# A change to a kernel

A Trainium2 kernel in raw Bass. Each change is traced through the code before it is run; then its result is given, and at the end why.

## The inputs

From the reference program:

~~~python
kernel_name = 'mk_xattn_ffn_d1_seqx_r8_8c0a59'
~~~

The reference program's inputs, by name, type and shape:

~~~text
x: float32 [32, 64, 128]
ctx_1024: float32 [32, 64, 128]
L0_xattn_Wq: float32 [128, 128]
L0_ffn_gate_W: float32 [128, 8]
L0_ffn_W1: float32 [8, 128, 256]
L0_ffn_b1: float32 [8, 256]
L0_ffn_W2: float32 [8, 256, 128]
L0_ffn_b2: float32 [8, 128]
~~~

## The kernel

This version passes the check below. Parts that the changes do not touch are left out, as marked.

~~~python
import concourse.bass as bass
from concourse import mybir
from contextlib import ExitStack
fp32 = mybir.dt.float32
fp16 = mybir.dt.float16
i32 = mybir.dt.int32
ALU = mybir.AluOpType
ACT = mybir.ActivationFunctionType
AX = mybir.AxisListType
class Chain:
    def __init__(self, engine, semaphore, base=0):
        self.engine, self.semaphore, self.base, self.count = engine, semaphore, base, 0
    def mark(self, instruction):
        instruction.then_inc(self.semaphore, 1)
        self.count += 1
    def wait(self):
        self.engine.wait_ge(self.semaphore, self.base + self.count)
    def link(self, instruction, meanwhile=None):
        self.mark(instruction)
        if meanwhile:
            meanwhile()
        self.wait()
def xattn_moe(nc, x, ctx, wq, gate_w, w1, b1, w2, b2, out):
    P = 128
    BATCH, SEQ, D = x.shape
    E, _, HID = w1.shape
    TOKENS = BATCH * SEQ
    TILES = TOKENS // P
    TG = 4
    GROUPS = TILES // TG
    GT = TG * P
    C = HID // P
# ... lines 33 to 35 left out
    SX, SW, SH = 16.0, 64.0, 16.0
# ... lines 37 to 39 left out
    Y_FREE = 2
    WARM_UP = 9
    PAIRS = E // 2
    NB2 = 3 * 32
    x_v = x.rearrange("b s d -> (b s) d").rearrange("(t p) d -> p t d", p=P)
    ctx_v = ctx.rearrange("b s d -> (b s) d").rearrange("(t p) d -> p t d", p=P)
# ... lines 46 to 53 left out
    with stack:
        def sb(name, shape, dt=fp32):
            return stack.enter_context(nc.sbuf_tensor(name, shape, dt))
        def bank(name):
            return stack.enter_context(nc.psum_tensor(name, [P, 512], fp32))
        def sem(name):
            return stack.enter_context(nc.semaphore(name))
        x_sb = sb("x_sb", [P, TILES, D])
        ctx_sb = sb("ctx_sb", [P, TILES, D])
# ... lines 63 to 66 left out
        w1_sb = sb("w1_sb", [P, E, HID])
        w2_sb = sb("w2_sb", [P, E, C, D])
# ... lines 69 to 72 left out
        half = sb("half", [P, TILES])
# ... lines 74 to 80 left out
        w1_hi = sb("w1_hi", [P, E, HID], fp16)
        w1_lo = sb("w1_lo", [P, E, HID], fp16)
        w2_hi = sb("w2_hi", [P, E, C, D], fp16)
# ... lines 84 to 88 left out
        mv = sb("mv", [P, TILES, 2])
        rstd = sb("rstd", [P, TILES])
        xT = sb("xT", [P, TG, P])
        ctxT = sb("ctxT", [P, TG, P])
        keysT = sb("keysT", [P, TG, P])
        values = sb("values", [P, TG, D])
# ... lines 95 to 106 left out
        logits = sb("logits", [P, TG, E])
# ... lines 108 to 113 left out
        above = sb("above", [P, TG, E])
        chosen = sb("chosen", [P, TG, E])
        sum_two = sb("sum_two", [P, TG])
# ... lines 117 to 123 stand in the diff
        x_lo = sb("x_lo", [P, GROUPS, GT], fp16)
        h = sb("h", [P, HB, GT])
        h_hi = sb("h_hi", [P, HB, GT], fp16)
        h_lo = sb("h_lo", [P, HB, GT], fp16)
        acc = sb("acc", [P, TILES, D])
        psA, psB, psC, psD = (bank(f"ps{c}") for c in "ABCD")
        psH = [bank(f"psH{i}") for i in range(2)]
        psY = [bank(f"psY{i}") for i in range(2)]
        LOOP_BANKS = {"xT": psA, "ctxT": psB, "keysT": psC, "values": psB, "scores": psA, "probsT": psB, "attn": psA,
# ... lines 133 to 145 stand in the diff
        warm_zero = sem("warm_zero")
        const_zero, const_ready = sem("const_zero"), sem("const_ready")
        prep_ps, gram_ps, gram_ready, wqT_ready = sem("prep_ps"), sem("gram_ps"), sem("gram_ready"), sem("wqT_ready")
        wq_c_ready, b1_ps = sem("wq_c_ready"), sem("b1_ps")
        b1_ready, small_hi, small_lo = sem("b1_ready"), sem("small_hi"), sem("small_lo")
        w1hi_ready, w1lo_ready = [sem(f"w1hi_ready{p}") for p in range(PAIRS)], sem("w1lo_ready")
        w2hi_ready, w2lo_ready = [sem(f"w2hi_ready{p}") for p in range(PAIRS)], sem("w2lo_ready")
        var_ready, rstd_ready = sem("var_ready"), sem("rstd_ready")
        xT_ps, xT_ready, ctxT_ps, ctxT_ready = sem("xT_ps"), sem("xT_ready"), sem("ctxT_ps"), sem("ctxT_ready")
        keysT_ps, keysT_ready, values_ps, values_ready = (
            sem("keysT_ps"), sem("keysT_ready"), sem("values_ps"), sem("values_ready"))
        scores_ps, neg_ready = sem("scores_ps"), sem("neg_ready")
        probs_ready, probsT_ps, probsT_ready = sem("probs_ready"), sem("probsT_ps"), sem("probsT_ready")
        attn_ps = sem("attn_ps")
        x1_ready, var2_ready, rstd2_ready = sem("x1_ready"), sem("var2_ready"), sem("rstd2_ready")
        xf_ready, xfT_ps, xhi_ready, xlo_ready = sem("xf_ready"), sem("xfT_ps"), sem("xhi_ready"), sem("xlo_ready")
        base_ready = sem("base_ready")
        logits_ps, below_ready, gate_exp_ready = sem("logits_ps"), sem("below_ready"), sem("gate_exp_ready")
        cat_ready, catT_ps, catT_ready, b2_ps, b2_added = (
            sem("cat_ready"), sem("catT_ps"), sem("catT_ready"), sem("b2_ps"), sem("b2_added"))
        z_ps, h_ready, hlo0_ready, hlo_ready = sem("z_ps"), sem("h_ready"), sem("hlo0_ready"), sem("hlo_ready")
        y_ps, y_used = sem("y_ps"), sem("y_used")
        dve_chain = sem("dve_chain")
# ... lines 169 to 181 stand in the diff
        def _(sp):
            sp.dma_start(x_sb[:, 0:TG, :], x_v[:, 0:TG, :]).then_inc(x_in[0], 16)
            sp.dma_start(ctx_sb[:, 0:TG, :], ctx_v[:, 0:TG, :]).then_inc(ctx_in[0], 16)
            def weights(p):
                e = slice(2 * p, 2 * p + 2)
                sp.dma_start(w1_sb[:, e, :], w1_v[:, e, :]).then_inc(w1_in[p], 16)
# ... lines 188 to 202 stand in the diff
            for g in range(0, GROUPS - 1):
                store(g)
            for t in range(0, TG, 2):
                i = (GROUPS - 1) * TG + t
                sp.wait_ge(y_used, Y_FREE + GROUPS * E - 1 + t + 2)
                sp.dma_start(out_v[:, i:i + 2, :], acc[:, i:i + 2, :]).then_inc(out_done, 16)
            sp.wait_ge(out_done, 16 * (GROUPS - 1 + TG // 2))
        @block.tensor
        def _(pe):
            def transposes(bank, src, ts, ready, wait=lambda t: None):
                for t in ts:
                    wait(t)
                    nc.tensor.transpose(tiles(bank)[:, t, :], src[:, t, :], ident[:, :]).then_inc(ready, 1)
            def x_transposes(a, ts, banks):
                transposes(banks["xT"], x_sb[:, bass.ts(a, TG), :], ts, xT_ps)
            def ctx_transposes(a, ts, banks):
                transposes(banks["ctxT"], ctx_sb[:, bass.ts(a, TG), :], ts, ctxT_ps)
            def key_product(a, ts, banks):
                pe.wait_ge(ctxT_ready, a * TG + ts[-1] + 1)
                cols = slice(ts[0] * P, (ts[-1] + 1) * P)
                nc.tensor.matmul(banks["keysT"][:, cols], gram[:, :], ctxT[:, ts[0]:ts[-1] + 1, :], start=True,
                                 stop=True).then_inc(keysT_ps, len(ts))
            def value_product(a, ts, banks):
                pe.wait_ge(ctxT_ready, a * TG + ts[-1] + 1)
                for t in ts:
                    nc.tensor.matmul(tiles(banks["values"])[:, t, :], ctxT[:, t, :], wqT[:, :], start=True,
                                     stop=True).then_inc(values_ps, 1)
            def score_product(a, ts, banks):
                pe.wait_ge(keysT_ready, a * TG + ts[-1] + 1)
                pe.wait_ge(xT_ready, a * TG + ts[-1] + 1)
                for t in ts:
                    nc.tensor.matmul(tiles(banks["scores"])[:, t, :], xT[:, t, :], keysT[:, t, :], start=True,
                                     stop=True).then_inc(scores_ps, 1)
            def probs_transposes(a, ts, banks):
                transposes(banks["probsT"], probs, ts, probsT_ps, lambda t: pe.wait_ge(probs_ready, a * TG + t + 1))
            def attention_product(a, ts, banks):
                pe.wait_ge(probsT_ready, a * TG + ts[-1] + 1)
                pe.wait_ge(values_ready, a * TG + ts[-1] + 1)
                for t in ts:
                    nc.tensor.matmul(tiles(banks["attn"])[:, t, :], probsT[:, t, :], values[:, t, :], start=True,
                                     stop=True).then_inc(attn_ps, 1)
            def xf_transposes(a, ts, banks):
                transposes(banks["xfT"], xf, ts, xfT_ps, lambda t: pe.wait_ge(xf_ready, a * TG + t + 1))
# ... lines 246 to 252 stand in the diff
                    last = nc.tensor.matmul(o, lo, gate_hi[:, :], start=False, stop=True)
                last.then_inc(logits_ps, 1)
            cat_ps = psD[0:NB2, 0:TG * P // 2].bitcast(fp16).rearrange("p (t n) -> p t n", n=P)
            def cat_transposes(g):
                pe.wait_ge(cat_ready, g + 1)
                for t in range(TG):
                    last = nc.tensor.transpose(cat_ps[:, t, :], weight_cat[:, t, :], ident16[:, :])
                last.then_inc(catT_ps, 1)
            def b2_product(g):
                pe.wait_ge(catT_ready, g + 1)
                for t in range(TG):
                    last = nc.tensor.matmul(tiles(psD)[:, t, :], weight_catT[:, t, :], b2_cat[:, :],
                                            start=True, stop=True)
                last.then_inc(b2_ps, 1)
            def hidden_product(g, e):
# ... lines 268 to 271 left out
                for c in range(C):
# ... lines 273 to 276 left out
                    if e == 0 and c == 0:
                        pe.wait_ge(xlo_ready, (g + 1) * TG)
                    nc.tensor.matmul(psH[c][:, :], w1_hi[:, e, w], x_lo[:, g, :], start=False,
                                     stop=True).then_inc(z_ps, 1)
            def output_product(g, e):
# ... lines 282 to 286 left out
                else:
                    pe.wait_ge(w2_in[e // 2], 16)
                pe.wait_ge(h_ready, (n + 1) * C)
                pe.wait_ge(y_used, n + 1)
                last_expert = n_is_last(g, e)
                def add_product(t, hidden, weights, start, stop):
                    o = LAST_BANKS[t][:, 0:D] if last_expert else tiles(psY[i])[:, t, :]
                    for c in range(C):
                        last = nc.tensor.matmul(o, hidden[:, C * i + c, t * P:(t + 1) * P], weights[:, e, c, :],
                                                start=start and c == 0, stop=stop and c == C - 1)
                    if stop and (last_expert or t == TG - 1):
                        last.then_inc(y_ps, 1)
                for t in range(TG):
# ... lines 300 to 302 left out
                    else:
                        add_product(t, h, w2_sb, True, True)
                if split:
                    pe.wait_ge(hlo_ready, splits(g, e))
# ... lines 307 to 335 stand in the diff
            pe.wait_ge(const_ready, 1)
            pe.wait_ge(wq_in, 16)
            nc.tensor.transpose(psB[:, 0:P], wq_sb[:, :], ident[:, :]).then_inc(prep_ps, 1)
            pe.wait_ge(x_in[0], 16)
# ... lines 340 to 342 left out
            nc.tensor.matmul(psD[:, 0:D], wq_sb[:, :], wq_c[:, :], start=True, stop=True).then_inc(gram_ps, 1)
            pe.wait_ge(ctx_in[0], 16)
# ... lines 345 to 351 left out
            for ts, banks in HALVES:
                score_product(0, ts, banks)
            for ts, banks in HALVES:
                probs_transposes(0, ts, banks)
            for ts, banks in HALVES:
# ... lines 357 to 366 stand in the diff
                tok = slice(ts[0] * P, (ts[-1] + 1) * P)
                for c in range(C):
                    w = slice(c * P, (c + 1) * P)
                    nc.tensor.matmul(psH[c][:, tok], w1_hi[:, 0, w], x_hi[:, 0, tok], start=True, stop=False)
                    nc.tensor.matmul(psH[c][:, tok], w1_hi[:, 0, w], x_lo[:, 0, tok], start=False, stop=False)
                    last = nc.tensor.matmul(psH[c][:, tok], w1_lo[:, 0, w], x_hi[:, 0, tok], start=False, stop=True)
                    if ts[-1] == TG - 1:
# ... lines 374 to 382 stand in the diff
                nc.scalar.activation(dst, src, ACT.Copy, scale=scale).then_inc(ready, 1)
            def evacuate(dst, bank, ps, ready, scale=1.0):
                def step(a, ts, banks):
                    act.wait_ge(ps, a * TG + ts[-1] + 1)
                    v = slice(ts[0], ts[-1] + 1)
                    nc.scalar.activation(dst[:, v, :], tiles(banks[bank])[:, v, :], ACT.Copy,
                                         scale=scale).then_inc(ready, len(ts))
                return step
            x_out = evacuate(xT, "xT", xT_ps, xT_ready)
            ctx_out = evacuate(ctxT, "ctxT", ctxT_ps, ctxT_ready)
            keys_out = evacuate(keysT, "keysT", keysT_ps, keysT_ready)
            values_out = evacuate(values, "values", values_ps, values_ready)
            probs_out = evacuate(probsT, "probsT", probsT_ps, probsT_ready)
            def softmax(a, ts, banks):
                for t in ts:
                    act.wait_ge(neg_ready, a * TG + t + 1)
                    nc.scalar.activation(probs[:, t, :], neg_s[:, t, :], ACT.Exp, bias=neg_max[:, t:t + 1],
                                         scale=-1.0, accum_out=row_sum[:, t:t + 1]).then_inc(probs_ready, 1)
            def x_hi_part(a, ts, banks):
                act.wait_ge(xfT_ps, a * TG + ts[-1] + 1)
                cols = slice(ts[0] * P, (ts[-1] + 1) * P)
                nc.scalar.activation(x_hi[:, a, cols], banks["xfT"][:, cols], ACT.Copy,
                                     scale=SX).then_inc(xhi_ready, len(ts))
            def gate_exps(a):
                act.wait_ge(below_ready, a + 1)
                nc.scalar.activation(gate_exp[:, :, :], below[:, :, :], ACT.Exp).then_inc(gate_exp_ready, 1)
            cat_ps = psD[0:NB2, 0:TG * P // 2].bitcast(fp16).rearrange("p (t n) -> p t n", n=P)
            def cat_out(g):
                act.wait_ge(catT_ps, g + 1)
                copy(weight_catT[:, :, :], cat_ps, catT_ready)
            def hidden_relu(g, e):
                n = g * E + e
                for c in range(C):
                    act.wait_ge(z_ps, n * C + c + 1)
                    scale = SH / (SX * SW) if is_split(g, e) else 1.0
                    bias = b1T[:, int(is_split(g, e)), e * C + c:e * C + c + 1]
                    if is_split(g, e):
# ... lines 420 to 441 stand in the diff
                copy(w1_hi[:, 2 * p:2 * p + 2, :], w1_sb[:, 2 * p:2 * p + 2, :], w1hi_ready[p], scale=SW)
            def w2_hi_part(p):
                act.wait_ge(w2_in[p], 16)
                copy(w2_hi[:, 2 * p:2 * p + 2, :, :], w2_sb[:, 2 * p:2 * p + 2, :, :], w2hi_ready[p], scale=SW)
# ... lines 446 to 453 left out
            for ts, banks in HALVES:
                keys_out(0, ts, banks)
            for ts, banks in HALVES:
                softmax(0, ts, banks)
            for ts, banks in HALVES:
                probs_out(0, ts, banks)
# ... lines 460 to 467 stand in the diff
            w1_hi_part(2)
            w2_hi_part(2)
            hidden_relu(0, 0)
# ... lines 471 to 479 stand in the diff
            nc.gpsimd.memset(ident16[:, :], 0.0).then_inc(const_zero, 1)
            nc.gpsimd.memset(mask[:, :], 0.0).then_inc(const_zero, 1)
# ... lines 482 to 494 left out
            nc.gpsimd.memset(half[:, :], -0.5).then_inc(const_ready, 1)
            nc.gpsimd.memset(weight_cat[:, :, :], 0.0).then_inc(const_ready, 1)
            nc.gpsimd.memset(b2_cat[:, :], 0.0).then_inc(const_ready, 1)
            pool.wait_ge(const_ready, 4)
            def attention_rstd(a, ts):
# ... lines 500 to 508 stand in the diff
                                        ALU.add).then_inc(base_ready, 1)
            def hidden_lo0(g, e):
                if is_split(g, e):
                    i = C * (e % 2)
# ... lines 513 to 544 stand in the diff
                return nc.vector.bn_stats(stats[:, t, :], x_sb[:, t, :])
            def mean_and_var(t0, t1, chain):
                for t in range(t0, t1):
                    last = nc.vector.bn_aggr(mv[:, t, :], stats[:, t, :])
                chain.link(last)
# ... lines 550 to 556 stand in the diff
                        scale=rstd[:, a * TG + t:a * TG + t + 1],
                        scalar=3e38, op0=ALU.add, op1=ALU.min,
                        accum_out=neg_max[:, t:t + 1]).then_inc(neg_ready, 1)
            def invert_sums(a, ts, chain):
                v = slice(ts[0], ts[-1] + 1)
                dve.wait_ge(probs_ready, a * TG + ts[-1] + 1)
                chain.mark(nc.vector.reciprocal(inv_sum[:, v], row_sum[:, v]))
            def residual(a, ts, banks):
                dve.wait_ge(attn_ps, a * TG + ts[-1] + 1)
                for t in ts:
                    last = nc.vector.scalar_tensor_tensor(
                        out=x1[:, t, :], in0=tiles(banks["attn"])[:, t, :], scalar=inv_sum[:, t:t + 1],
                        in1=x_sb[:, a * TG + t, :], op0=ALU.mult, op1=ALU.add)
                last.then_inc(x1_ready, len(ts))
            def second_stats(a, ts):
                dve.wait_ge(x1_ready, a * TG + ts[-1] + 1)
                for t in ts:
                    last = nc.vector.bn_stats(stats2[:, t, :], x1[:, t, :])
                return last
            def second_variance(a, ts, chain):
                v = slice(ts[0], ts[-1] + 1)
                for t in ts:
                    last = nc.vector.bn_aggr(mv2[:, t, :], stats2[:, t, :])
                chain.link(last)
                nc.vector.tensor_scalar(var2[:, v], mv2[:, v, 1], EPS, None, ALU.add).then_inc(var2_ready, len(ts))
            def residual_and_norm(a, ts, banks, chain):
                chain.wait()
                residual(a, ts, banks)
                chain.link(second_stats(a, ts))
                second_variance(a, ts, chain)
            def second_norm(a, ts):
                for t in ts:
                    dve.wait_ge(rstd2_ready, a * TG + t + 1)
                    nc.vector.tensor_scalar(xf[:, t, :], x1[:, t, :], mv2[:, t, 0:1], rstd2[:, t:t + 1],
                                            ALU.subtract, ALU.mult).then_inc(xf_ready, 1)
            def x_lo_part(a, ts, banks):
                dve.wait_ge(xhi_ready, a * TG + ts[-1] + 1)
                cols = slice(ts[0] * P, (ts[-1] + 1) * P)
                nc.vector.scalar_tensor_tensor(out=x_lo[:, a, cols], in0=banks["xfT"][:, cols], scalar=SX,
                                               in1=x_hi[:, a, cols], op0=ALU.mult,
                                               op1=ALU.subtract).then_inc(xlo_ready, len(ts))
            first, second = top8[:, :, 0], top8[:, :, 1]
# ... lines 599 to 605 stand in the diff
                chain.link(last)
                TT(below[:, :, :], logits[:, :, :], over(first, E), ALU.subtract).then_inc(below_ready, 1)
                TT(is_second[:, :, :], logits[:, :, :], over(second, E), ALU.is_equal)
                TT(one_above[:, :], first, second, ALU.is_gt)
                chain.link(TT(above[:, :, :], logits[:, :, :], over(second, E), ALU.is_gt))
            def gate_choice(a, chain, meanwhile):
# ... lines 612 to 620 left out
            def gate_weights(a, chain):
                dve.wait_ge(gate_exp_ready, a + 1)
                chain.link(TT(chosen[:, :, :], chosen[:, :, :], gate_exp[:, :, :], ALU.mult))
                nc.vector.reduce_sum(sum_two[:, :], chosen[:, :, :], axis=AX.X)
                chain.link(nc.vector.reduce_sum(sum_all[:, :], gate_exp[:, :, :], axis=AX.X))
                chain.link(nc.vector.scalar_tensor_tensor(out=sum_two[:, :], in0=sum_all[:, :], scalar=1e-8,
# ... lines 627 to 634 stand in the diff
                                               in1=weight_cat[:, :, 0:E], op0=ALU.mult,
                                               op1=ALU.subtract).then_inc(cat_ready, 1)
                dve.wait_ge(cat_ready, a + 1)
            def hidden_lo(g, e):
                if is_split(g, e):
                    i = C * (e % 2) + 1
                    dve.wait_ge(h_ready, (g * E + e + 1) * C)
                    nc.vector.tensor_tensor(h_lo[:, i, :], h[:, i, :], h_hi[:, i, :],
                                            ALU.subtract).then_inc(hlo_ready, 1)
            def add_expert(g, e):
# ... lines 645 to 648 left out
                else:
                    dve.wait_ge(y_used, Y_FREE + n)
                for t in range(TG):
                    o = acc[:, g * TG + t, :]
                    y = tiles(psY[e % 2])[:, t, :]
# ... lines 654 to 660 stand in the diff
                if not n_is_last(g, e):
                    last.then_inc(y_used, 1)
            def add_b2(g):
                dve.wait_ge(b2_ps, g + 1)
                dve.wait_ge(y_used, Y_FREE + g * E + 3)
                o = acc[:, bass.ts(g, TG), :]
# ... lines 667 to 692 stand in the diff
            dve.wait_ge(wq_in, 16)
            chain.link(nc.vector.bn_stats(wq_stats[:, :], wq_sb[:, :]))
            chain.link(nc.vector.bn_aggr(wq_mv[:, :], wq_stats[:, :]))
            nc.vector.tensor_scalar(wq_c[:, :], wq_sb[:, :], wq_mv[:, 0:1], None, ALU.subtract).then_inc(wq_c_ready, 1)
            dve.wait_ge(x_in[0], 16)
            for t in range(TG):
                last = row_stats(t)
            chain.link(last)
            mean_and_var(0, TG, chain)
            def first_values(ts, banks):
                v = slice(ts[0], ts[-1] + 1)
                dve.wait_ge(values_ps, ts[-1] + 1)
                nc.vector.tensor_copy(values[:, v, :], tiles(banks["values"])[:, v, :]).then_inc(values_ready, 2)
            def w1_lo_part(p):
                dve.wait_ge(w1hi_ready[p], 1)
                w = (slice(None), slice(2 * p, 2 * p + 2), slice(None))
                nc.vector.scalar_tensor_tensor(out=w1_lo[w], in0=w1_sb[w], scalar=SW, in1=w1_hi[w],
                                               op0=ALU.mult, op1=ALU.subtract).then_inc(w1lo_ready, 1)
            def w2_lo_part(p):
                dve.wait_ge(w2hi_ready[p], 1)
                w = (slice(None), slice(2 * p, 2 * p + 2), slice(None), slice(None))
                nc.vector.scalar_tensor_tensor(out=w2_lo[w], in0=w2_sb[w], scalar=SW, in1=w2_hi[w],
                                               op0=ALU.mult, op1=ALU.subtract).then_inc(w2lo_ready, 1)
            def small_parts():
# ... lines 717 to 720 left out
                for r in rows:
                    last = nc.vector.tensor_scalar(b2_cat[r, :], b2_rows[r, :], SW, None, ALU.mult)
                last.then_inc(small_hi, 1)
                dve.wait_ge(small_hi, 1)
                nc.vector.scalar_tensor_tensor(out=gate_lo[:, :], in0=gate_sb[:, :], scalar=SW, in1=gate_hi[:, :],
                                               op0=ALU.mult, op1=ALU.subtract)
# ... lines 727 to 737 stand in the diff
            w1_lo_part(0)
            small_parts()
            for ts, banks in HALVES:
                invert_sums(0, ts, chain)
            chain.wait()
            for ts, banks in HALVES:
                residual(0, ts, banks)
            for ts, banks in HALVES:
                chain.mark(second_stats(0, ts))
# ... lines 747 to 774 stand in the diff
    import numpy as _np
    import concourse.bacc as _bacc
# ... lines 777 to 790 left out
~~~

## The check

Each version is built for the chip and then run in the instruction-level simulator with its race detector on. The run must end, and the outputs must be finite and agree with the reference within bounds. A version can fail by a data race, a semaphore race, a deadlock, NaN or inf, wrong values, a read of memory that it has not written, or a refusal by the build. The simulator fills memory that was never written with NaN and refuses most reads of bytes that still belong to an earlier tile.

## Change 1, to the kernel above

~~~diff
--- before.py
+++ after.py
@@ -117,7 +117,7 @@
         sum_all = sb("sum_all", [P, TG])
         inv_two = sb("inv_two", [P, TG])
         weight = sb("weight", [P, TG, E])
-        weight_y = sb("weight_y", [P, TG, E])
+        weight_y = sb("weight_y", [P, 2, TG, E])
         weight_cat = sb("weight_cat", [P, TG, NB2], fp16)
         weight_catT = sb("weight_catT", [NB2, TG, P], fp16)
         x_hi = sb("x_hi", [P, GROUPS, GT], fp16)
@@ -133,13 +133,14 @@
                       "xfT": psB}
         HEAD_BANKS = [{"ctxT": p, "xT": q, "keysT": r, "values": p, "scores": q, "probsT": r, "attn": s, "xfT": s}
                       for p, q, r, s in ((psH[0], psH[1], psC, psD), (psY[0], psY[1], psA, psB))]
+        FIRST_BANKS = dict(LOOP_BANKS, ctxT=psC, keysT=psY[1], values=psC)
         LAST_BANKS = (psY[1], psA, psB, psC)
         ALL = range(TG)
         HALVES = list(zip((range(0, 2), range(2, 4)), HEAD_BANKS))
         def n_is_last(g, e):
             return isinstance(g, int) and g * E + e == GROUPS * E - 1
         wq_in, small_in = sem("wq_in"), sem("small_in")
-        x_in, ctx_in = [sem("x_in0"), sem("x_in_rest")], [sem("ctx_in0"), sem("ctx_in_rest")]
+        x_in, ctx_in = [sem("x_in0"), sem("x_in1"), sem("x_in_rest")], [sem("ctx_in0"), sem("ctx_in1"), sem("ctx_in_rest")]
         w1_in = [sem(f"w1_in{p}") for p in range(PAIRS)]
         w2_in = [sem(f"w2_in{p}") for p in range(PAIRS)]
         out_done = sem("out_done")
@@ -169,13 +170,19 @@
         block = stack.enter_context(nc.Block())
         def tiles(t):
             return t[:, :].rearrange("p (t n) -> p t n", n=P)
+        SLOTS = 2 * E
         CAT_T, B2_PRODUCT, B2_ADD = 3, 4, 5
-        X_T, KEYS, VALUES, SCORES, MAX, EXPS, PROBS_T, ATTN = 0, 1, 2, 2, 2, 3, 5, 7
-        RESIDUAL, NORM2, XF_T, X_LO, LOGITS, GATE_TOP = 7, 8, 11, 11, 14, 14
+        X_T, KEYS, VALUES, SCORES, PROBS_T, ATTN, XF_T, LOGITS = 11, 13, 14, 14, 19, 21, 25, 28
+        X_OUT, KEYS_OUT, VALUES_OUT, EXPS, PROBS_OUT, X_HI, GATE_EXP = 11, 13, 14, 15, 19, 25, 28
+        STATS, MAX, RESIDUAL, NORM2, X_LO, GATE_TOP, CHOICE, WEIGHTS = 8, 14, 21, 22, 25, 28, 29, 31
+        FIRST_RSTD, RSTD, BASE = 9, 21, 25
         def run(steps, slot):
-            for at, step in steps:
-                if at == slot:
-                    step()
+            for at, first, step in steps:
+                for a in range(first, GROUPS):
+                    if max(0, (a - 2) * SLOTS + at) == slot:
+                        step(a)
+        def banks_of(a):
+            return FIRST_BANKS if a == 1 else LOOP_BANKS
         def over(ap, n):
             return ap.unsqueeze(2).broadcast_to([P, TG, n])
         @block.sync
@@ -188,15 +195,17 @@
                 sp.dma_start(w2_sb[:, e, :, :].rearrange("p e c n -> p (e c) n"),
                              w2_v[:, 2 * p * C:(2 * p + 2) * C, :]).then_inc(w2_in[p], 16)
             weights(0)
-            sp.dma_start(x_sb[:, TG:, :], x_v[:, TG:, :]).then_inc(x_in[1], 16)
+            sp.dma_start(x_sb[:, TG:2 * TG, :], x_v[:, TG:2 * TG, :]).then_inc(x_in[1], 16)
+            sp.dma_start(ctx_sb[:, TG:2 * TG, :], ctx_v[:, TG:2 * TG, :]).then_inc(ctx_in[1], 16)
             sp.dma_start(gate_sb[:, :], gate_w).then_inc(small_in, 16)
             sp.dma_start(b1_rows[:, :], b1.rearrange("e (c p) -> (e c) p", p=P)).then_inc(small_in, 16)
             for q in range(3):
                 sp.dma_start(b2_rows[32 * q:32 * q + E, :], b2).then_inc(small_in, 16)
             weights(1)
-            sp.dma_start(ctx_sb[:, TG:, :], ctx_v[:, TG:, :]).then_inc(ctx_in[1], 16)
             for p in range(2, PAIRS):
                 weights(p)
+            sp.dma_start(x_sb[:, 2 * TG:, :], x_v[:, 2 * TG:, :]).then_inc(x_in[2], 16)
+            sp.dma_start(ctx_sb[:, 2 * TG:, :], ctx_v[:, 2 * TG:, :]).then_inc(ctx_in[2], 16)
             def store(g):
                 sp.wait_ge(y_used, Y_FREE + (g + 1) * E)
                 sp.dma_start(out_v[:, bass.ts(g, TG), :], acc[:, bass.ts(g, TG), :]).then_inc(out_done, 16)
@@ -246,7 +255,7 @@
             def logit_product(a):
                 pe.wait_ge(xlo_ready, (a + 1) * TG)
                 for t in range(TG):
-                    o = psC[:, t * E:(t + 1) * E]
+                    o = psD[:, t * E:(t + 1) * E]
                     hi, lo = (v[:, a, t * P:(t + 1) * P] for v in (x_hi, x_lo))
                     nc.tensor.matmul(o, hi, gate_hi[:, :], start=True, stop=False)
                     nc.tensor.matmul(o, hi, gate_lo[:, :], start=False, stop=False)
@@ -307,29 +316,33 @@
                     pe.wait_ge(hlo0_ready, splits(g, e))
                     for t in range(TG):
                         add_product(t, h_lo, w2_hi, False, last_expert or t == TG - 1)
-            def group(g, attention):
-                a, banks = g + 1, LOOP_BANKS
-                def key_step():
-                    pe.wait_ge(below_ready, a)
-                    key_product(a, ALL, banks)
-                def probs_step():
-                    pe.wait_ge(values_ready, (a + 1) * TG)
-                    probs_transposes(a, ALL, banks)
-                steps = [(CAT_T, lambda: cat_transposes(g)), (B2_PRODUCT, lambda: b2_product(g))]
-                if attention:
-                    steps += [(X_T, lambda: ctx_transposes(a, ALL, banks)), (X_T, lambda: x_transposes(a, ALL, banks)),
-                              (KEYS, key_step), (VALUES, lambda: value_product(a, ALL, banks)),
-                              (SCORES, lambda: score_product(a, ALL, banks)),
-                              (PROBS_T, probs_step), (ATTN, lambda: attention_product(a, ALL, banks)),
-                              (XF_T, lambda: xf_transposes(a, ALL, banks)), (LOGITS, lambda: logit_product(a))]
+            def probs_step(a):
+                pe.wait_ge(values_ready, (a + 1) * TG)
+                probs_transposes(a, ALL, LOOP_BANKS)
+            def inputs_step(a):
+                pe.wait_ge(xlo_ready, a * TG)
+                pe.wait_ge(ctx_in[2], 16)
+                pe.wait_ge(x_in[2], 16)
+                ctx_transposes(a, ALL, LOOP_BANKS)
+                x_transposes(a, ALL, LOOP_BANKS)
+            steps = [(X_T, 2, inputs_step), (KEYS, 2, lambda a: key_product(a, ALL, LOOP_BANKS)), (VALUES, 2, lambda a: value_product(a, ALL, LOOP_BANKS)),
+                     (SCORES, 2, lambda a: score_product(a, ALL, LOOP_BANKS)), (PROBS_T, 1, probs_step),
+                     (ATTN, 1, lambda a: attention_product(a, ALL, LOOP_BANKS)),
+                     (XF_T, 1, lambda a: xf_transposes(a, ALL, LOOP_BANKS)), (LOGITS, 1, logit_product)]
+            group_steps = {CAT_T: cat_transposes, B2_PRODUCT: b2_product}
+            def after(g, slot):
+                run(steps, g * SLOTS + slot)
+                if slot in group_steps:
+                    group_steps[slot](g)
+            def group(g):
                 for e in range(E):
                     if e < E - 1:
                         hidden_product(g, e + 1)
-                    elif attention:
+                    elif g + 1 < GROUPS:
                         hidden_product(g + 1, 0)
-                    run(steps, 2 * e)
+                    after(g, 2 * e)
                     output_product(g, e)
-                    run(steps, 2 * e + 1)
+                    after(g, 2 * e + 1)
             pe.wait_ge(warm_zero, 1)
             for _ in range(WARM_UP):
                 nc.tensor.matmul(psA[:, :], warm[:, 0:P], warm[:, :], start=True, stop=True)
@@ -357,10 +370,15 @@
                 attention_product(0, ts, banks)
             pe.wait_ge(small_in, 16 * 5)
             nc.tensor.transpose(psY[0][:, 0:E * C], b1_rows[:, :], ident[0:E * C, 0:E * C]).then_inc(b1_ps, 1)
+            pe.wait_ge(x_in[1], 16)
+            x_transposes(1, ALL, FIRST_BANKS)
             pe.wait_ge(ctx_in[1], 16)
-            pe.wait_ge(x_in[1], 16)
+            ctx_transposes(1, ALL, FIRST_BANKS)
+            key_product(1, ALL, FIRST_BANKS)
+            value_product(1, ALL, FIRST_BANKS)
             for ts, banks in HALVES:
                 xf_transposes(0, ts, banks)
+            score_product(1, ALL, FIRST_BANKS)
             pe.wait_ge(w1lo_ready, 1)
             for ts, banks in HALVES:
                 pe.wait_ge(xlo_ready, ts[-1] + 1)
@@ -374,9 +392,8 @@
                         last.then_inc(z_ps, 1)
             pe.wait_ge(small_lo, 1)
             logit_product(0)
-            for g in range(0, GROUPS - 1):
-                group(g, True)
-            group(GROUPS - 1, False)
+            for g in range(GROUPS):
+                group(g)
         @block.scalar
         def _(act):
             def copy(dst, src, ready, scale=1.0):
@@ -420,22 +437,25 @@
                         nc.scalar.activation(h_hi[:, C * (e % 2) + c, :], psH[c][:, :], ACT.Relu, bias=bias, scale=scale)
                     nc.scalar.activation(h[:, C * (e % 2) + c, :], psH[c][:, :], ACT.Relu, bias=bias,
                                          scale=scale).then_inc(h_ready, 1)
-            def group(g, attention):
-                a = g + 1
-                steps = [(CAT_T, lambda: cat_out(g))]
-                banks = LOOP_BANKS
-                if attention:
-                    steps += [(X_T, lambda: ctx_out(a, ALL, banks)), (X_T, lambda: x_out(a, ALL, banks)),
-                              (KEYS, lambda: keys_out(a, ALL, banks)), (VALUES, lambda: values_out(a, ALL, banks)),
-                              (EXPS, lambda: softmax(a, ALL, banks)), (PROBS_T, lambda: probs_out(a, ALL, banks)),
-                              (XF_T, lambda: x_hi_part(a, ALL, banks)), (GATE_TOP, lambda: gate_exps(a))]
+            def inputs_out(a):
+                ctx_out(a, ALL, LOOP_BANKS)
+                x_out(a, ALL, LOOP_BANKS)
+            steps = [(X_OUT, 2, inputs_out), (KEYS_OUT, 2, lambda a: keys_out(a, ALL, LOOP_BANKS)),
+                     (VALUES_OUT, 2, lambda a: values_out(a, ALL, LOOP_BANKS)),
+                     (EXPS, 1, lambda a: softmax(a, ALL, LOOP_BANKS)), (PROBS_OUT, 1, lambda a: probs_out(a, ALL, LOOP_BANKS)),
+                     (X_HI, 1, lambda a: x_hi_part(a, ALL, LOOP_BANKS)), (GATE_EXP, 1, gate_exps)]
+            def after(g, slot):
+                run(steps, g * SLOTS + slot)
+                if slot == CAT_T:
+                    cat_out(g)
+            def group(g):
                 for e in range(E):
                     if e < E - 1:
                         hidden_relu(g, e + 1)
-                    elif attention:
+                    elif g + 1 < GROUPS:
                         hidden_relu(g + 1, 0)
-                    run(steps, 2 * e)
-                    run(steps, 2 * e + 1)
+                    after(g, 2 * e)
+                    after(g, 2 * e + 1)
             act.dma_start(wq_sb[:, :], wq).then_inc(wq_in, 16)
             def w1_hi_part(p):
                 act.wait_ge(w1_in[p], 16)
@@ -460,8 +480,10 @@
             act.wait_ge(b1_ps, 1)
             nc.scalar.activation(b1T[:, 0, :], psY[0][:, 0:E * C], ACT.Copy, scale=SX * SW)
             copy(b1T[:, 1, :], psY[0][:, 0:E * C], b1_ready, scale=SH)
-            w1_hi_part(1)
-            w2_hi_part(1)
+            x_out(1, ALL, FIRST_BANKS)
+            ctx_out(1, ALL, FIRST_BANKS)
+            keys_out(1, ALL, FIRST_BANKS)
+            values_out(1, ALL, FIRST_BANKS)
             for ts, banks in HALVES:
                 x_hi_part(0, ts, banks)
             act.wait_ge(b1_ready, 1)
@@ -471,9 +493,8 @@
             gate_exps(0)
             w1_hi_part(3)
             w2_hi_part(3)
-            for g in range(0, GROUPS - 1):
-                group(g, True)
-            group(GROUPS - 1, False)
+            for g in range(GROUPS):
+                group(g)
         @block.gpsimd
         def _(pool):
             nc.gpsimd.memset(ident[:, :], 0.0).then_inc(const_zero, 1)
@@ -500,9 +521,10 @@
                 v = slice(ts[0], ts[-1] + 1)
                 pool.wait_ge(var2_ready, a * TG + ts[-1] + 1)
                 nc.gpsimd.tensor_tensor(rstd2[:, v], var2[:, v], half[:, v], ALU.pow).then_inc(rstd2_ready, len(ts))
-            def first_rstd(t, n):
-                nc.gpsimd.tensor_tensor(rstd[:, bass.ds(t, n)], mv[:, bass.ds(t, n), 1], half[:, 0:n],
-                                        ALU.pow).then_inc(rstd_ready, n)
+            def first_rstd(a):
+                pool.wait_ge(var_ready, (a + 1) * TG)
+                nc.gpsimd.tensor_tensor(rstd[:, bass.ts(a, TG)], mv[:, bass.ts(a, TG), 1], half[:, 0:TG],
+                                        ALU.pow).then_inc(rstd_ready, TG)
             def base_sum(a):
                 pool.wait_ge(xf_ready, (a + 1) * TG)
                 nc.gpsimd.tensor_tensor(acc[:, bass.ts(a, TG), :], x1[:, :, :], xf[:, :, :],
@@ -513,32 +535,32 @@
                     pool.wait_ge(h_ready, (g * E + e) * C + 1)
                     nc.gpsimd.tensor_tensor(h_lo[:, i, :], h[:, i, :], h_hi[:, i, :],
                                             ALU.subtract).then_inc(hlo0_ready, 1)
-            def group(g, attention):
-                a = g + 1
-                steps = [(NORM2, lambda: attention_rstd(a, ALL)), (XF_T, lambda: base_sum(a))] if attention else []
+            steps = [(FIRST_RSTD, 2, first_rstd), (RSTD, 1, lambda a: attention_rstd(a, ALL)), (BASE, 1, base_sum)]
+            def group(g):
                 for e in range(E):
                     if e < E - 1:
                         hidden_lo0(g, e + 1)
-                    elif attention:
+                    elif g + 1 < GROUPS:
                         hidden_lo0(g + 1, 0)
-                    run(steps, 2 * e)
-                    run(steps, 2 * e + 1)
-            pool.wait_ge(var_ready, TG)
-            first_rstd(0, TG)
-            pool.wait_ge(w1_in[0], 16)
-            nc.gpsimd.tensor_scalar(w1_hi[:, 0:2, :], w1_sb[:, 0:2, :], SW, None, ALU.mult).then_inc(w1hi_ready[0], 1)
-            pool.wait_ge(w2_in[0], 16)
-            nc.gpsimd.tensor_scalar(w2_hi[:, 0:2, :, :], w2_sb[:, 0:2, :, :], SW, None,
-                                    ALU.mult).then_inc(w2hi_ready[0], 1)
+                    run(steps, g * SLOTS + 2 * e)
+                    run(steps, g * SLOTS + 2 * e + 1)
+            def weights_hi(p):
+                pool.wait_ge(w1_in[p], 16)
+                nc.gpsimd.tensor_scalar(w1_hi[:, 2 * p:2 * p + 2, :], w1_sb[:, 2 * p:2 * p + 2, :], SW, None,
+                                        ALU.mult).then_inc(w1hi_ready[p], 1)
+                pool.wait_ge(w2_in[p], 16)
+                nc.gpsimd.tensor_scalar(w2_hi[:, 2 * p:2 * p + 2, :, :], w2_sb[:, 2 * p:2 * p + 2, :, :], SW, None,
+                                        ALU.mult).then_inc(w2hi_ready[p], 1)
+            first_rstd(0)
+            weights_hi(0)
+            weights_hi(1)
             for ts, banks in HALVES:
                 attention_rstd(0, ts)
+            first_rstd(1)
             base_sum(0)
-            pool.wait_ge(var_ready, TILES)
-            first_rstd(TG, TILES - TG)
             hidden_lo0(0, 0)
-            for g in range(0, GROUPS - 1):
-                group(g, True)
-            group(GROUPS - 1, False)
+            for g in range(GROUPS):
+                group(g)
         @block.vector
         def _(dve):
             def row_stats(t):
@@ -550,7 +572,7 @@
                 nc.vector.tensor_scalar(mv[:, t0:t1, 1], mv[:, t0:t1, 1], EPS, None, ALU.add).then_inc(var_ready, t1 - t0)
             def mask_and_max(a, ts, banks):
                 dve.wait_ge(scores_ps, a * TG + ts[-1] + 1)
-                dve.wait_ge(rstd_ready, TG if a == 0 else TILES)
+                dve.wait_ge(rstd_ready, (a + 1) * TG)
                 for t in ts:
                     nc.vector.tensor_tensor_reduce(
                         out=neg_s[:, t, :], in0=tiles(banks["scores"])[:, t, :], in1=mask[:, :],
@@ -599,7 +621,7 @@
             TT = nc.vector.tensor_tensor
             def gate_top(a, chain):
                 dve.wait_ge(logits_ps, a + 1)
-                chain.link(nc.vector.tensor_scalar(logits[:, :, :], psC[:, 0:TG * E].rearrange("p (t e) -> p t e", e=E),
+                chain.link(nc.vector.tensor_scalar(logits[:, :, :], psD[:, 0:TG * E].rearrange("p (t e) -> p t e", e=E),
                                                    1.0 / (SX * SW), None, ALU.mult))
                 for t in range(TG):
                     last = nc.vector.max(top8[:, t, :], logits[:, t, :])
@@ -627,8 +649,11 @@
                                                           in1=sum_two[:, :], op0=ALU.mult, op1=ALU.add))
                 chain.link(nc.vector.reciprocal(inv_two[:, :], sum_two[:, :]))
                 chain.link(TT(weight[:, :, :], chosen[:, :, :], over(inv_two[:, :], E), ALU.mult))
-                dve.wait_ge(y_used, Y_FREE + a * E)
-                nc.vector.tensor_scalar(weight_y[:, :, :], weight[:, :, :], 1.0 / (SH * SW), None, ALU.mult)
+                if a >= 2:
+                    dve.wait_ge(y_used, Y_FREE + (a - 1) * E)
+                if a >= 1:
+                    dve.wait_ge(catT_ps, a)
+                nc.vector.tensor_scalar(weight_y[:, a % 2, :, :], weight[:, :, :], 1.0 / (SH * SW), None, ALU.mult)
                 nc.vector.tensor_scalar(weight_cat[:, :, 64:64 + E], weight[:, :, :], SX, None, ALU.mult)
                 chain.link(nc.vector.tensor_scalar(weight_cat[:, :, 0:E], weight[:, :, :], SX, None, ALU.mult))
                 nc.vector.scalar_tensor_tensor(out=weight_cat[:, :, 32:32 + E], in0=weight[:, :, :], scalar=SX,
@@ -654,7 +679,7 @@
                     if n_is_last(g, e):
                         dve.wait_ge(y_ps, n + t + 1)
                         y = LAST_BANKS[t][:, 0:D]
-                    last = nc.vector.scalar_tensor_tensor(out=o, in0=y, scalar=weight_y[:, t, e:e + 1], in1=o,
+                    last = nc.vector.scalar_tensor_tensor(out=o, in0=y, scalar=weight_y[:, g % 2, t, e:e + 1], in1=o,
                                                           op0=ALU.mult, op1=ALU.add)
                     if n_is_last(g, e):
                         last.then_inc(y_used, 1)
@@ -667,26 +692,34 @@
                 nc.vector.scalar_tensor_tensor(out=o, in0=tiles(psD), scalar=1.0 / (SX * SW), in1=o,
                                                op0=ALU.mult, op1=ALU.add).then_inc(b2_added, 1)
                 dve.wait_ge(b2_added, g + 1)
-            LINKS = 2 + 14
-            def group(g, attention, chain):
-                a = g + 1
-                steps = [(B2_ADD, lambda: add_b2(g))]
-                if attention:
-                    banks = LOOP_BANKS
-                    steps += [(MAX, lambda: mask_and_max(a, ALL, banks)),
-                              (RESIDUAL, lambda: invert_sums(a, ALL, chain)), (RESIDUAL, lambda: residual_and_norm(a, ALL, banks, chain)),
-                              (NORM2, lambda: second_norm(a, ALL)), (X_LO, lambda: x_lo_part(a, ALL, banks)),
-                              (GATE_TOP, lambda: gate_top(a, chain))]
-                gate_choice(g, chain, [lambda: hidden_lo(g, 1), None, None, None])
-                gate_weights(g, chain)
+            def statistics(a):
+                dve.wait_ge(x_in[2], 16)
+                for t in range(a * TG, (a + 1) * TG):
+                    last = row_stats(t)
+                chain.link(last)
+                mean_and_var(a * TG, (a + 1) * TG, chain)
+            def second_variance_step(a):
+                invert_sums(a, ALL, chain)
+                residual_and_norm(a, ALL, LOOP_BANKS, chain)
+            def choice_step(a):
+                gate_choice(a, chain, None)
+            steps = [(STATS, 2, statistics), (MAX, 2, lambda a: mask_and_max(a, ALL, banks_of(a))),
+                     (RESIDUAL, 1, second_variance_step), (NORM2, 1, lambda a: second_norm(a, ALL)),
+                     (X_LO, 1, lambda a: x_lo_part(a, ALL, LOOP_BANKS)), (GATE_TOP, 1, lambda a: gate_top(a, chain)),
+                     (CHOICE, 1, choice_step), (WEIGHTS, 1, lambda a: gate_weights(a, chain))]
+            def after(g, slot):
+                run(steps, g * SLOTS + slot)
+                if slot == B2_ADD:
+                    add_b2(g)
+            def group(g):
                 for e in range(E):
-                    if 0 < e < E - 1:
+                    if e < E - 1:
                         hidden_lo(g, e + 1)
-                    elif e and attention:
+                    elif g + 1 < GROUPS:
                         hidden_lo(g + 1, 0)
-                    run(steps, 2 * e)
+                    after(g, 2 * e)
                     add_expert(g, e)
-                    run(steps, 2 * e + 1)
+                    after(g, 2 * e + 1)
             nc.vector.memset(warm[:, :], 0.0).then_inc(warm_zero, 1)
             dve.sem_inc(y_used, Y_FREE)
             chain = Chain(dve, dve_chain)
@@ -727,11 +760,6 @@
                 nc.vector.scalar_tensor_tensor(out=b2_cat[rows[2], :], in0=b2_rows[rows[2], :], scalar=SW,
                                                in1=b2_cat[rows[2], :], op0=ALU.mult,
                                                op1=ALU.subtract).then_inc(small_lo, 1)
-            def more_stats(t0, t1):
-                dve.wait_ge(x_in[1], 16)
-                for t in range(t0, t1):
-                    last = row_stats(t)
-                return last
             for ts, banks in HALVES:
                 first_values(ts, banks)
                 mask_and_max(0, ts, banks)
@@ -747,28 +775,27 @@
             chain.wait()
             for ts, banks in HALVES:
                 second_variance(0, ts, chain)
-            more_stats(TG, 2 * TG)
+            dve.wait_ge(x_in[1], 16)
+            for t in range(TG, 2 * TG):
+                last = row_stats(t)
+            chain.mark(last)
             for ts, banks in HALVES:
                 second_norm(0, ts)
+            chain.wait()
+            mean_and_var(TG, 2 * TG, chain)
             w2_lo_part(0)
             for ts, banks in HALVES:
                 x_lo_part(0, ts, banks)
-            chain.mark(more_stats(2 * TG, TILES))
+            mask_and_max(1, ALL, FIRST_BANKS)
             w1_lo_part(1)
-            w2_lo_part(1)
-            chain.wait()
-            mean_and_var(TG, TILES, chain)
-            hidden_lo(0, 0)
             gate_top(0, chain)
+            gate_choice(0, chain, [lambda: w2_lo_part(1), lambda: hidden_lo(0, 0), None, None])
+            gate_weights(0, chain)
             for p in range(2, PAIRS):
                 w1_lo_part(p)
                 w2_lo_part(p)
-            LINKS_BEFORE = chain.count
-            for g in range(0, GROUPS - 1):
-                inner = Chain(dve, dve_chain, LINKS_BEFORE + g * LINKS)
-                group(g, True, inner)
-                assert inner.count == LINKS, inner.count
-            group(GROUPS - 1, False, Chain(dve, dve_chain, LINKS_BEFORE + (GROUPS - 1) * LINKS))
+            for g in range(GROUPS):
+                group(g)
 _INS = ['x', 'ctx_1024', 'L0_xattn_Wq', 'L0_ffn_gate_W', 'L0_ffn_W1', 'L0_ffn_b1', 'L0_ffn_W2', 'L0_ffn_b2']
 _OUTS = [((32, 64, 128), 'float32')]
 def kernel(**inputs):
~~~

### Trace

1. Hunks in order.
- `weight_y` becomes `[P, 2, TG, E]`, indexed `a % 2` and `g % 2`.
- `FIRST_BANKS` is added: for a=1, ctxT and values use psC and keysT uses psY[1]. `x_in` and `ctx_in` get three semaphores each.
- `run` maps step a to slot `max(0, (a - 2) * SLOTS + at)`.
- SP splits the x and ctx loads into group 0, group 1 and the rest.
- PE moves the logits from psC to psD, drops the `below_ready` wait, computes group 1's scores in the head and adds `inputs_step`.
- ACT evacuates group 1 in the head and loses `w1_hi_part(1)` and `w2_hi_part(1)`.
- Pool gains `weights_hi(1)` and a per-group `first_rstd`.
- DVE gets a per-group rstd wait, gate steps as slots, one `Chain`, and `gate_choice(a, chain, None)`.

2. Sizes. `out` is (32, 64, 128), so there are 2048 tokens, TILES=16, GROUPS=4. `w1_hi_part(3)` is the last pair, so E=8 and SLOTS=16. `weight_y` grows by 128 bytes, and two semaphores are added.

3. Slots by hand.
- a=1: EXPS 15 gives -1, clipped to 0; PROBS_T 3, ATTN 5, NORM2 6, XF_T 9, LOGITS 12, CHOICE 13, WEIGHTS 15.
- a=2: STATS 8, X_T 11, KEYS 13, SCORES 14, EXPS 15, PROBS_T 19, ATTN 21, LOGITS 28, WEIGHTS 31.
- a=3: X_T 27, SCORES 30, LOGITS 44, WEIGHTS 47.

Groups start at slots 0, 16, 32 and 48. Each group's weights come in the slot before its first, and nothing falls past slot 63.

4. Are the head banks free for a=1?
- x_transposes(1) fills psA, last the probsT of half 2. `attention_product(0)` has waited for `probsT_ready` 4, after ACT's read.
- ctx goes to psC, last the probsT of half 1; the same wait covers it.
- keysT goes to psY[1], last scores of half 2. DVE's read precedes `neg_ready`, the Exp and `probs_ready`, which PE waited on.
- value_product(1) overwrites ctxT in psC after `ctxT_ready` 8, when ctx_out(1) has read it.
- score_product(1) overwrites xT in psA after `xT_ready` 8.
- output_product(0,1) later reuses psY[1]; score_product(1) has waited for `keysT_ready` 8.

The Trainium skill says matmuls start and complete in program order, so PE's earlier reads of xT, ctxT, keysT and values precede ACT's overwrites, which wait on counts of 8.

5. Can the head deadlock?
- PE issues x, ctx, keys, values, xf(0), scores(1), hidden(0,0), logits(0). ACT runs x_out, ctx_out, keys_out, values_out, then x_hi_part(0). The orders match.
- Pool's `weights_hi(1)` waits only on DMAs, then attention_rstd(0) feeds second_norm(0).
- first_rstd(1) waits for `var_ready` 8, which DVE gives before `mask_and_max(1)` asks for `rstd_ready` 8.
- ACT's hidden_relu(0,0) stands before gate_exps(0).

There is no cycle. `w1hi_ready[1]` and `w2hi_ready[1]` each keep one incrementer, now Pool.

6. Does psD tolerate the logits? logit_product(0) waits for `xlo_ready` 4, after ACT and DVE read xfT half 1. cat_transposes(0) at slot 3 waits for `cat_ready` 1, after gate_top(0). The b2 product at slot 4 is read by add_b2 at slot 5, which ends with `dve.wait_ge(b2_added, g + 1)`. logit_product(1) at slot 12 waits for `xlo_ready` 8, signalled by DVE at slot 9. The middle trip repeats with 21, 25 and 28; the last with 37, 41 and 44. The logits are read before each next `cat_ready`, so psD is ordered throughout.

7. psA, psB and psC in the loop. probs_transposes(1) at slot 3 writes psB, where xfT half 2 was; `xlo_ready` 4 covers it. attention(1) overwrites scores in psA after `probs_ready`. `inputs_step(2)` waits for `xlo_ready` 8: DVE's x_lo_part(1) read psB after ACT's x_hi_part, and DVE's residual(1) read psA earlier. key_product(2) writes psC, where values(1) was; probs_step(1) waited for `values_ready` 8. For a=3, keysT(2) is covered by `keysT_ready` 12. Dropping `below_ready` follows the logits out of psC.

8. Slot-order deadlock. At slot 14 DVE wants `scores_ps` 12. PE reaches that after hidden_product(1,0), before output_product(0,7); output_product(0,6) needs `y_used` 7, five adds, already made. ACT runs hidden_relu(1,0), then values_out(2); both precede softmax(2) at slot 15. Pool's first_rstd(2) at slot 9 waits for `var_ready` 12 from DVE slot 8. At slot 12 the logits, gate_top and gate_exps run in a forward line.

9. Small buffers. mask_and_max(1) overwrites neg_max and neg_s after invert_sums(0) waited for all `probs_ready`. row_sum and probs are covered by the same chain. `weight_y[1]` has no earlier reader at a=1; a=2 waits for `y_used` 10, all of group 0's adds. weight_cat's rewrite waits for `catT_ps` >= a, so PE's reads are done. gate_exp(1) is written after `below_ready` 2, which DVE gives after the linked reads of gate_weights(0).

10. x1 and xf against Pool's base_sum. residual(1) at slot 5 overwrites x1 after three add_expert calls. The wait on `base_ready` stands in no printed line; lines 645 to 648 are left out. As add_expert reads base_sum's acc, it needs that wait, but this cannot be confirmed here. residual(2) at slot 21 has the same relation to base_sum(1) at slot 9.

11. Does the single chain count right? Every mark adds one and waits use the running count, so removing `LINKS` is consistent. The pending mark for row_stats(4..7) is waited on before mean_and_var(TG, 2 * TG).

12. Is `gate_choice(a, chain, None)` legal? The head passes four entries and the old code always passed a list. `Chain.link` accepts None, but lines 612 to 620 are left out, so whether the body subscripts `meanwhile` cannot be settled. A subscript would stop the build.

13. New loads: x_in[1] and x_in[2] gate row_stats(4) onward and row_stats(8) onward; inputs_step waits on both third semaphores. The last expert's psA, psB and psC are evacuated by then.

14. No printed line yields a race, a cycle or a stale read. The riskiest new access is the logits' write to psD at slot 12 over b2's product, closed by `dve.wait_ge(b2_added, g + 1)` before x_lo_part's `xlo_ready`. The open risk is the None argument in unseen lines. The forecast is a pass.

Verdict before the run: it passes the check (chance of passing: 68 in 100).

### Result

The version passed the check.

## Why change 1 passed

A near version failed with a data race:

~~~text
PsumBankConflict: PSUM bank conflict (core 0): PE WRITE(psB) and the earlier Activation READ(psB) both use PSUM bank 1, partitions 0-31, and nothing orders them: the earlier instruction is Activation instruction #55 and engine PE is only synchronized with Activation instructions through #54.
Prior Instruction I-1575 : ACT Activation out=[dt.float16@x_hi_set+512:[[2048, 128], [1, 512]]] in=[dt.float32@psB_set:[[512, 128], [1, 512]], 0, 16, 0] func=ActivationFunctionType.Copy  update:S[xhi_ready]+=4
[cut]
~~~

From that version to this one:

~~~diff
--- before.py
+++ after.py
@@ -256,5 +256,5 @@
                 pe.wait_ge(xlo_ready, (a + 1) * TG)
                 for t in range(TG):
-                    o = psC[:, t * E:(t + 1) * E]
+                    o = psD[:, t * E:(t + 1) * E]
                     hi, lo = (v[:, a, t * P:(t + 1) * P] for v in (x_hi, x_lo))
                     nc.tensor.matmul(o, hi, gate_hi[:, :], start=True, stop=False)
@@ -317,16 +317,14 @@
                     for t in range(TG):
                         add_product(t, h_lo, w2_hi, False, last_expert or t == TG - 1)
-            def key_step(a):
-                pe.wait_ge(below_ready, a)
-                key_product(a, ALL, LOOP_BANKS)
             def probs_step(a):
                 pe.wait_ge(values_ready, (a + 1) * TG)
                 probs_transposes(a, ALL, LOOP_BANKS)
             def inputs_step(a):
+                pe.wait_ge(xlo_ready, a * TG)
                 pe.wait_ge(ctx_in[2], 16)
                 pe.wait_ge(x_in[2], 16)
                 ctx_transposes(a, ALL, LOOP_BANKS)
                 x_transposes(a, ALL, LOOP_BANKS)
-            steps = [(X_T, 2, inputs_step), (KEYS, 2, key_step), (VALUES, 2, lambda a: value_product(a, ALL, LOOP_BANKS)),
+            steps = [(X_T, 2, inputs_step), (KEYS, 2, lambda a: key_product(a, ALL, LOOP_BANKS)), (VALUES, 2, lambda a: value_product(a, ALL, LOOP_BANKS)),
                      (SCORES, 2, lambda a: score_product(a, ALL, LOOP_BANKS)), (PROBS_T, 1, probs_step),
                      (ATTN, 1, lambda a: attention_product(a, ALL, LOOP_BANKS)),
@@ -394,5 +392,4 @@
                         last.then_inc(z_ps, 1)
             pe.wait_ge(small_lo, 1)
-            pe.wait_ge(values_ready, 2 * TG)
             logit_product(0)
             for g in range(GROUPS):
@@ -625,5 +622,5 @@
             def gate_top(a, chain):
                 dve.wait_ge(logits_ps, a + 1)
-                chain.link(nc.vector.tensor_scalar(logits[:, :, :], psC[:, 0:TG * E].rearrange("p (t e) -> p t e", e=E),
+                chain.link(nc.vector.tensor_scalar(logits[:, :, :], psD[:, 0:TG * E].rearrange("p (t e) -> p t e", e=E),
                                                    1.0 / (SX * SW), None, ALU.mult))
                 for t in range(TG):
~~~

The easiest place to break is `inputs_step(2)` at slot 11, which transposes ctx into psB. At slot 9 `xf_transposes(1)` filled psB, and ACT's `x_hi_part(1)` and DVE's `x_lo_part(1)` read it. `logit_product(1)`, which also waits for `xlo_ready` 8, comes only at slot 12, too late. The line that orders the write is `pe.wait_ge(xlo_ready, a * TG)`, 8 for a=2 and 12 for a=3. DVE's increment follows its own psB read and its wait on `xhi_ready`, so one wait covers both readers.

The near version lacks that line. Its message names I-1575, the ACT read of psB with `x_hi_set+512` and `xhi_ready` +4: 512 is GT, so this is `x_hi_part(1)`. The cut text does not print the PE instruction; it is likely the first ctx transpose of `inputs_step(2)`. The old kernel issued the next group's inputs at slot 0, after the previous group's slot-14 logit wait.

The rule, from the message, is that PE may not write a bank while nothing orders it after ACT's read. The Trainium skill says such an overlap on one bank and quadrant raises an error on trn2; on a chip it was not run. The near diff also moves the logits to psD; that move is not what the message concerns.

The trace in hindsight. The forecast was right. Step 7 decided it: "`inputs_step(2)` waits for `xlo_ready` 8" closes the exact pair the near version hit, with `x_hi_part(1)` included. Step 14 named the psD logits as the riskiest access; the near run's failure was at psB. 

Steps 10 and 12 rested on left-out lines. The pass settles both for the simulator: `residual(1)` and `residual(2)` are ordered after the `base_sum` reads of x1, and `gate_choice(a, chain, None)` builds.

To carry over. When steps are moved to earlier slots on a shared PSUM bank, list that bank's last readers on every engine and check that the writer's wait for them comes before the moved write, not in a step that now follows it.
